# Gate stage of the feed-forward block: ScalarE rounding, magnitude and sigmoid steps, and the VectorE max and product steps, interleaved across units

A Trainium2 kernel in raw Bass, reviewed for correctness before it was run.

## The reference

~~~python
import numpy as np
import jax
import jax.numpy as jnp
def _softmax(x, axis=-1):
    return jax.nn.softmax(x, axis=axis)
def _gelu(x):
    return jax.nn.gelu(x, approximate=True)
def _silu(x):
    return jax.nn.silu(x)
def _sigmoid(x):
    return jax.nn.sigmoid(x)
def _layernorm(x, axis=-1, eps=1e-05):
    m = jnp.mean(x, axis=axis, keepdims=True)
    v = jnp.var(x, axis=axis, keepdims=True)
    return (x - m) / jnp.sqrt(v + eps)
def _scatter_add(tgt, idx, src, axis=0):
    return tgt.at[idx].add(src)
def _segment_sum(src, seg, n):
    return jax.ops.segment_sum(src, seg, n)
kernel_name = 'mk_flamingo_gated_d1_seqx_r4_c33102'
def setup_inputs(seed: int=0):
    np.random.seed(seed)
    _w = jnp.asarray
    def _rec_inputs():
        import jax
        import jax.numpy as jnp
        _rk = jax.random.key(seed)
        x = 7.22e-05 + 1 * jax.random.normal(jax.random.fold_in(_rk, 1), (4, 1024, 256), jnp.float32)
        _lenS = 1024 - jax.random.randint(jax.random.fold_in(_rk, 7), (4,), 0, max(1, 1024 // 4) + 1, jnp.int32)
        _lenS2 = 154 - jax.random.randint(jax.random.fold_in(_rk, 8), (4,), 0, max(1, 154 // 4) + 1, jnp.int32)
        _ctx_1024P = jax.random.normal(jax.random.fold_in(_rk, 11), (4, 16, 256), jnp.float32)
        _ctx_1024c = jax.random.dirichlet(jax.random.fold_in(_rk, 511), 0.3 * jnp.ones((16,), jnp.float32), (4, 154))
        _ctx_1024t = jnp.einsum('bsk,bkd->bsd', _ctx_1024c, _ctx_1024P)
        _ctx_1024t = _ctx_1024t * jax.lax.rsqrt(jnp.mean(jnp.square(_ctx_1024t)) + 1e-12) * 0.953939
        ctx_1024 = -0.000514642 + 1.00011 * (_ctx_1024t + 0.3 * jax.random.normal(jax.random.fold_in(_rk, 611), (4, 154, 256), jnp.float32))
        _g = jax.random.normal(jax.random.fold_in(_rk, 9001), (2, 1), jnp.float32)
        _g = jnp.sign(_g) * jnp.maximum(jnp.abs(_g), 1.0) + (_g == 0) * 1.0
        g_xattn = _g[0]
        g_ffn = _g[1]
        return (x, ctx_1024, g_xattn, g_ffn)
    x, ctx_1024, g_xattn, g_ffn = _rec_inputs()
    def _L0_xattn_setup():
        import jax, jax.numpy as jnp
        import numpy as np
        B, L_ENC, L_DEC, D = (16, 128, 128, 256)
        key = jax.random.key(seed)
        k1, k2, k3, k4, k5, k6 = jax.random.split(key, 6)
        encoder_hc = jax.random.normal(k1, (B, L_ENC, D), dtype=jnp.float32)
        decoder_hq = jax.random.normal(k2, (B, L_DEC, D), dtype=jnp.float32)
        w_sim = jax.random.normal(k3, (3 * D,), dtype=jnp.float32) * 0.02
        b_sim = jax.random.normal(k4, (1,), dtype=jnp.float32) * 0.02
        W_qv = jax.random.normal(k5, (4 * D, D), dtype=jnp.float32) * 0.02
        b_qv = jax.random.normal(k6, (D,), dtype=jnp.float32) * 0.02
        return {'encoder_hc': encoder_hc, 'decoder_hq': decoder_hq, 'w_sim': w_sim, 'b_sim': b_sim, 'W_qv': W_qv, 'b_qv': b_qv}
    _L0_xattn_all = _L0_xattn_setup()
    _L0_xattn_in = {k: v for k, v in _L0_xattn_all.items() if k in ('w_sim', 'b_sim', 'W_qv', 'b_qv')}
    del _L0_xattn_all
    def _L0_ffn_setup():
        import jax, jax.numpy as jnp
        import numpy as np
        BLOCK = 32
        W_BITS = 4
        ACT_BITS = 16
        def act_qdq(x):
            qmax = 2.0 ** (ACT_BITS - 1) - 1.0
            scale = jnp.maximum(jnp.max(jnp.abs(x)) / qmax, 1e-12)
            return jnp.clip(jnp.round(x / scale), -qmax - 1.0, qmax) * scale
        def fixed_qdq_u16(x):
            scale = 1.0 / 65536.0
            return jnp.clip(jnp.round(x / scale), 0.0, 65535.0) * scale
        def lpbq_dequant(w):
            O, I = w.shape
            qmax = 2.0 ** (W_BITS - 1) - 1.0
            wb = w.reshape(O, I // BLOCK, BLOCK)
            s = jnp.maximum(jnp.max(jnp.abs(wb), axis=-1, keepdims=True) / qmax, 1e-12)
            wq = jnp.clip(jnp.round(wb / s), -qmax - 1.0, qmax) * s
            return wq.reshape(O, I)
        key = jax.random.key(seed)
        k1, k2, k3, k4 = jax.random.split(key, 4)
        B, S, H, I = (2, 1024, 256, 768)
        x = jax.random.normal(k1, (B, S, H), jnp.float32)
        w_gate = jax.random.normal(k2, (I, H), jnp.float32) * 0.02
        w_up = jax.random.normal(k3, (I, H), jnp.float32) * 0.02
        w_down = jax.random.normal(k4, (H, I), jnp.float32) * 0.02
        return {'x': x, 'w_gate': w_gate, 'w_up': w_up, 'w_down': w_down}
    _L0_ffn_all = _L0_ffn_setup()
    _L0_ffn_in = {k: v for k, v in _L0_ffn_all.items() if k in ('w_gate', 'w_up', 'w_down')}
    del _L0_ffn_all
    return {'x': x, 'ctx_1024': ctx_1024, 'g_xattn': g_xattn, 'g_ffn': g_ffn, 'L0_xattn_w_sim': _L0_xattn_in['w_sim'], 'L0_xattn_b_sim': _L0_xattn_in['b_sim'], 'L0_xattn_W_qv': _L0_xattn_in['W_qv'], 'L0_xattn_b_qv': _L0_xattn_in['b_qv'], 'L0_ffn_w_gate': _L0_ffn_in['w_gate'], 'L0_ffn_w_up': _L0_ffn_in['w_up'], 'L0_ffn_w_down': _L0_ffn_in['w_down']}
def reference(x, ctx_1024, g_xattn, g_ffn, L0_xattn_w_sim, L0_xattn_b_sim, L0_xattn_W_qv, L0_xattn_b_qv, L0_ffn_w_gate, L0_ffn_w_up, L0_ffn_w_down):
    import jax
    import jax.numpy as jnp
    def _L0_xattn_ref(encoder_hc, decoder_hq, w_sim, b_sim, W_qv, b_qv):
        import jax, jax.numpy as jnp
        import numpy as np
        B, L_ENC, L_DEC, D = (16, 128, 128, 256)
        d = encoder_hc.shape[-1]
        w1, w2, w3 = (w_sim[:d], w_sim[d:2 * d], w_sim[2 * d:])
        Sim = (encoder_hc @ w1)[:, :, None] + (decoder_hq @ w2)[:, None, :] + jnp.einsum('bid,bjd->bij', encoder_hc * w3, decoder_hq) + b_sim[0]
        A = jax.nn.softmax(Sim, axis=2)
        hq_hat = jnp.einsum('bij,bjd->bid', A, decoder_hq)
        Batt = jax.nn.softmax(jnp.max(Sim, axis=2), axis=1)
        hc_bar = jnp.einsum('bi,bid->bd', Batt, encoder_hc)[:, None, :]
        hc_hat = jnp.broadcast_to(hc_bar, encoder_hc.shape)
        feats = jnp.concatenate([encoder_hc, hq_hat, encoder_hc * hq_hat, encoder_hc * hc_hat], axis=-1)
        hcq = feats @ W_qv + b_qv
        return hcq
    def _L0_ffn_ref(x, w_gate, w_up, w_down):
        import jax, jax.numpy as jnp
        import numpy as np
        BLOCK = 32
        W_BITS = 4
        ACT_BITS = 16
        def act_qdq(x):
            qmax = 2.0 ** (ACT_BITS - 1) - 1.0
            scale = jnp.maximum(jnp.max(jnp.abs(x)) / qmax, 1e-12)
            return jnp.clip(jnp.round(x / scale), -qmax - 1.0, qmax) * scale
        def fixed_qdq_u16(x):
            scale = 1.0 / 65536.0
            return jnp.clip(jnp.round(x / scale), 0.0, 65535.0) * scale
        def lpbq_dequant(w):
            O, I = w.shape
            qmax = 2.0 ** (W_BITS - 1) - 1.0
            wb = w.reshape(O, I // BLOCK, BLOCK)
            s = jnp.maximum(jnp.max(jnp.abs(wb), axis=-1, keepdims=True) / qmax, 1e-12)
            wq = jnp.clip(jnp.round(wb / s), -qmax - 1.0, qmax) * s
            return wq.reshape(O, I)
        x = act_qdq(x)
        up = act_qdq(x @ lpbq_dequant(w_up).T)
        gate = act_qdq(x @ lpbq_dequant(w_gate).T)
        sig = fixed_qdq_u16(jax.nn.sigmoid(gate))
        gate = act_qdq(gate * sig)
        o = act_qdq(gate * up)
        return o @ lpbq_dequant(w_down).T
    x = x + jnp.tanh(g_xattn[0]) * _L0_xattn_ref(_layernorm(x, axis=-1), ctx_1024, L0_xattn_w_sim, L0_xattn_b_sim, L0_xattn_W_qv, L0_xattn_b_qv)
    x = x + jnp.tanh(g_ffn[0]) * _L0_ffn_ref(_layernorm(x, axis=-1), L0_ffn_w_gate, L0_ffn_w_up, L0_ffn_w_down)
    return x
_drawn_inputs = setup_inputs
def setup_inputs(seed=0):
    import zlib
    import numpy as np
    out = dict(_drawn_inputs(seed))
    spreads = {}
    factors = {'L0_xattn_b_qv': 3.707}
    for name, (base, spread) in spreads.items():
        noise = np.random.default_rng([zlib.crc32(name.encode()), seed]).standard_normal(out[name].shape)
        drawn = base * np.exp(spread * noise) if base else spread * noise
        out[name] = jnp.asarray(drawn.astype(out[name].dtype))
    for name, factor in factors.items():
        out[name] = (out[name] * factor).astype(out[name].dtype)
    return out
~~~

## The kernel before

This version passed the check below.

Parts that the change does not touch are left out, as marked.

~~~python
from contextlib import ExitStack
import concourse.bass as bass
from concourse import mybir
from concourse.alu_op_type import AluOpType as ALU
F32 = mybir.dt.float32
F32R = mybir.dt.float32r
F16 = mybir.dt.float16
BF16 = mybir.dt.bfloat16
I16 = mybir.dt.int16
U16 = mybir.dt.uint16
I32 = mybir.dt.int32
ACT = mybir.ActivationFunctionType
AX = mybir.AxisListType
RMAX = bass.bass_isa.ReduceOp.max
ds = bass.ds
P = 128
B, S, D = 4, 1024, 256
J = 154
JP = J // 2
FF = 768
KD = D // P
KF = FF // P
TOK = B * S
TB = S // P
NP = TB // 2
PT = 2 * P
HALF = TOK // 2
NU = 2 * KF
CH = 512
NC = TOK // CH
CD = 256
ND = TOK // CD
SLOTS = 4
QB = 32
NB = FF * D // P // QB
WE = FF * D // P
QMAX = 32767.0
EPS = 1e-12
LN_EPS = 1e-5
COLS = 320
W_SCALE = 2.0 ** 11
def build(nc, x, ctx, g_xattn, g_ffn, w_sim, b_sim, w_qv, b_qv, w_gate, w_up, w_down, out):
    x1_dram = nc.dram_tensor("x1_scratch", (TOK, D), F32, kind="Internal").ap()
# ... lines 44 to 50 left out
    def place(where, name, shape, dt, size_of={F32: 4, F32R: 4, I32: 4, F16: 2, BF16: 2, I16: 2, U16: 2}):
# ... lines 52 to 57 left out
        return nc.alloc_sbuf_tensor_at(name, shape, dt, offset=at)
    r_hid = region(KF * TOK * 4)
    r_sgn = region(KF * TOK * 2)
    r_x = region(2 * KD * TOK * 2)
    r_wg = region(2 * KD * FF * 2)
    r_wu = region(2 * KD * FF * 2)
    r_wd = region(2 * KF * D * 2)
    r_tmp = region(12288)
    r_own = region(512 + 1280)
# ... lines 67 to 71 left out
    def col(n=1):
        used[0] += n
        assert used[0] <= COLS
        return cols[:, used[0] - n:used[0]]
    hid = place(copy_of(r_hid), "hid", [P, KF, TOK], F32)
    gq = place(copy_of(r_sgn), "gq", [P, KF, TOK], I16)
    a = copy_of(r_x)
    xh = place(a, "xh", [P, KD, TOK], F16)
# ... lines 80 to 86 left out
    a = copy_of(r_wd)
    wdh = place(a, "wdh", [P, KF, D], F16)
    wdl = place(a, "wdl", [P, KF, D], F16)
    a = copy_of(r_tmp)
    ag = place(a, "ag", [P, 2, HALF], I16)
# ... lines 92 to 94 left out
    pq = [place(a, "pq0", [P, HALF], I16), place(copy_of(r_wg), "pq1", [P, HALF], I16)]
    oq = place(copy_of(r_tmp), "oq", [P, 2, KF, CD], I16)
    a = copy_of(r_x)
    oh = place(a, "oh", [P, 2, KF, CD], F16)
    ol = place(a, "ol", [P, 2, KF, CD], F16)
    xo = place([r_wg[0], r_wu[1]], "xo", [P, SLOTS, CD // P, D], F32)
    a = copy_of(r_sgn)
# ... lines 102 to 159 left out
    ymx = col(B * NP)
    gmx, umx, pmx, omx = col(NU), col(NU), col(NU), col(NU)
    c_m1, c_ngm, c_es, c_rs, c_hc = col(), col(), col(), col(), col(KD)
    c_t2 = col(2)
# ... lines 164 to 166 left out
    c_loc, c_all = col(5), col(5)
    c_sx, c_ix, c_kg, c_kgq, c_ku, c_kuq = (col() for _ in range(6))
    c_sg, c_rg, c_cg, c_kp, c_kpq = (col() for _ in range(5))
    c_su, c_ru, c_cu, c_sp, c_rp, c_cp = (col() for _ in range(6))
    c_ko, c_so, c_ro, c_co, c_ft, c_fin = (col() for _ in range(6))
    SUM = P + D + 8
    ps = [nc.alloc_psum_tensor(f"ps{i}", [P, 4, 512], F32) for i in range(2)]
# ... lines 174 to 183 left out
    with ExitStack() as stack:
        def sem(name):
            return stack.enter_context(nc.semaphore(name))
# ... lines 187 to 204 left out
        wchain, wmax_rdy, wall_rdy, wq_rdy, wqi_rdy, wqf_rdy, wn_rdy, wt_ps, wth_rdy, wt_rdy = map(
            sem, ("wchain", "wmax_rdy", "wall_rdy", "wq_rdy", "wqi_rdy", "wqf_rdy", "wn_rdy", "wt_ps", "wth_rdy", "wt_rdy"))
        loc_rdy, all_rdy, chain, scales = map(sem, ("loc_rdy", "all_rdy", "chain", "scales"))
        xqi_rdy, xh_rdy, xq_rdy, unit_ps, gm_done = map(sem, ("xqi_rdy", "xh_rdy", "xq_rdy", "unit_ps", "gm_done"))
        half_free = [sem("half0_free"), sem("half1_free")]
        gq_rdy, ag_rdy, sig_rdy, sq_rdy, p_rdy, pq_rdy, au_rdy, o_rdy = map(
            sem, ("gq_rdy", "ag_rdy", "sig_rdy", "sq_rdy", "p_rdy", "pq_rdy", "au_rdy", "o_rdy"))
        oqa_rdy, sgn_rdy, oqs_rdy, oh_rdy, os_rdy, dn_ps, fin_rdy = map(
            sem, ("oqa_rdy", "sgn_rdy", "oqs_rdy", "oh_rdy", "os_rdy", "dn_ps", "fin_rdy"))
# ... lines 214 to 224 left out
        def w_seen(m, q):
            return w_banks[m][q] if m == 2 else w_banks[m][q].rearrange("p (k n) -> p k n", k=KD)
        def ge(eng, s, n):
            if not isinstance(n, int) or n > 0:
                eng.wait_ge(s, n)
# ... lines 230 to 232 left out
        def _(sp):
# ... lines 234 to 244 left out
            sp.dma_start(wr[:, 2, :].rearrange("p (k n) -> p k n", n=FF),
                         w_down.rearrange("(k p) n -> p k n", p=P)).then_inc(wffn_in, 16)
            with sp.Fori(1, B) as b:
                sp.wait_ge(cxT_ps, b)
                sp.wait_ge(cx_rdy, b)
                sp.dma_start(cx[:], ctx_v[ds(b, 1)].rearrange("b p k d -> p (b k) d")).then_inc(cx_in, 16)
            with sp.Fori(0, B) as b:
                sp.wait_ge(x1_rdy, b * NP + NP)
                sp.dma_start(x1_v[:, ds(b * TB, TB), :], xa[:, ds(b * TB, TB), :]).then_inc(x1_out, 16)
            sp.wait_ge(x1_out, 16 * B)
            sp.wait_ge(unit_ps, 3 * NU)
            sp.wait_ge(o_rdy, NU)
            for i in range(SLOTS):
                sp.dma_start(xo[:, i], x1_v[:, 2 * i:2 * i + 2, :]).then_inc(xo_in[i], 16)
            def store(g, i):
                sp.wait_ge(fin_rdy, g * SLOTS + i + 1)
                sp.dma_start(out_v[:, ds((g * SLOTS + i) * 2, 2), :], xo[:, i]).then_inc(out_out[i], 16)
            with sp.Fori(0, ND // SLOTS - 1) as g:
                for i in range(SLOTS):
                    store(g, i)
# ... lines 265 to 271 left out
        def _(pool):
# ... lines 273 to 292 left out
            def y_std(f, s):
                pool.wait_ge(vp2_done, f * NP + s + 1)
                ge(pool, y_rdy, f * NP + s)
                pool.tensor_tensor(rstd2, vp2, mhalf[:, 0:2], ALU.pow).then_inc(rstd2_rdy, 1)
            def weight_q(m, i):
# ... lines 298 to 328 left out
            scores(0, False)
            with pool.Fori(1, B) as b:
                product(b - 1, 0)
                context_k(b)
# ... lines 333 to 344 left out
        def _(pe):
# ... lines 346 to 353 left out
            def turn_context(b):
                pe.wait_ge(cx_in, 16 * b + 16)
                ge(pe, hTf_rdy, b * NP)
                for k in range(2):
                    for d in range(KD):
# ... lines 359 to 377 left out
            def project(f, s):
                pe.wait_ge(hql_rdy, f * 4 + (s // 2) * 2 + 2)
                pe.wait_ge(prl_rdy, f * 4 + (s // 2) * 2 + 2)
                ge(pe, x1_rdy, f * NP + max(s - 1, 0))
                for t in range(2):
                    q = slice(s * PT + t * P, s * PT + (t + 1) * P)
# ... lines 384 to 390 left out
            def turn_y(f, s):
                pe.wait_ge(y_rdy, f * NP + s + 1)
                ge(pe, yT_rdy, f * NP + s)
                for d in range(KD):
                    for t in range(2):
# ... lines 396 to 398 left out
            def score(b, s):
                pe.wait_ge(htl_rdy, b * NP + s + 1)
                if s == 0:
                    pe.wait_ge(cp_rdy, b + 1)
                    ge(pe, hc_rdy, b)
                elif s == 1:
                    ge(pe, pf_rdy, b * 4)
                else:
                    pe.wait_ge(sc_rdy, b * NP + s - 1)
# ... lines 408 to 412 left out
            def turn_a(b, s):
                pe.wait_ge(a_rdy, b * NP + s + 1)
                ge(pe, at_rdy, b * NP + s)
                for k in range(2):
                    for t in range(2):
# ... lines 418 to 420 left out
            def attend(b, hf, d):
                if hf == 0 and d == 1:
                    pe.wait_ge(sc_rdy, b * NP + NP)
                if d == 0:
                    pe.wait_ge(at_rdy, b * NP + 2 * hf + 2)
                    pe.wait_ge(cx_rdy, b + 1)
                ge(pe, pf_rdy, b * 4 + (hf * 2 - 1 + d if hf else 0))
                mm = three(hq_bank[d], [(cxh[0:JP, k, d * P:(d + 1) * P], cxl[0:JP, k, d * P:(d + 1) * P],
                                         ath[hf][0:JP, k, :], atl[hf][0:JP, k, :]) for k in range(2)])
# ... lines 430 to 484 left out
            scores(0, False)
            with pe.Fori(1, B) as b:
                summary(b - 1, True)
                scores(b, True)
# ... lines 489 to 515 left out
            def hidden(wh, wl, done, passed):
                with pe.Fori(0, KF) as k:
                    for hf in range(2):
                        pe.wait_ge(half_free[hf], k + 1 + done)
                        for q in range(4):
                            c = 4 * hf + q
# ... lines 522 to 529 left out
            hidden(wgh, wgl, 0, 0)
            hidden(wuh, wul, KF, 1)
            hidden(wuh, wul, 2 * KF, 2)
            def down(c, par):
                pe.wait_ge(os_rdy, c + 1)
                ge(pe, fin_rdy, c - 1)
                for t in range(CD // P):
                    q = slice(t * P, (t + 1) * P)
                    mm = three(ps[par][:, 0, t * D:(t + 1) * D],
                               [(oh[:, par, k, q], ol[:, par, k, q], wdh[:, k, :], wdl[:, k, :]) for k in range(KF)])
                mm.then_inc(dn_ps, 1)
            for i in range(SLOTS):
                if i < 2:
                    pe.wait_ge(half_free[i], 3 * KF + 1)
                down(i, i % 2)
            with pe.Fori(1, ND // SLOTS) as g:
                for i in range(SLOTS):
                    down(g * SLOTS + i, i % 2)
        @block.scalar
        def _(act):
# ... lines 550 to 556 left out
            def turned_h(b, s):
                act.wait_ge(hT_ps, b * NP + s + 1)
                ge(act, pf_rdy, 4 * b)
                act.activation(hTf[:, :, s * PT:(s + 1) * PT], tb_bank.rearrange("p (d n) -> p d n", d=KD),
                               ACT.Copy).then_inc(hTf_rdy, 1)
# ... lines 562 to 584 left out
            def turned_a(b, s):
                act.wait_ge(at_ps, b * NP + s + 1)
                ge(act, hq_ps, 4 * b)
                act.activation(ath[s // 2][0:JP, :, (s % 2) * PT:(s % 2 + 1) * PT],
                               ab_bank[0:JP, :].rearrange("p (k n) -> p k n", k=2), ACT.Copy).then_inc(ath_rdy, 1)
# ... lines 590 to 598 left out
            def turned_context(b):
                act.wait_ge(cxT_ps, b + 1)
                ge(act, cbi_ps, b)
                ge(act, cpf_rdy, b)
                act.activation(cxT[:], tb_bank[:, 0:2 * J].rearrange("p (d j) -> p d j", d=KD), ACT.Copy).then_inc(cxT_rdy, 1)
            def context_v(b):
                ge(act, hq_ps, 4 * b)
                act.wait_ge(cx_in, 16 * b + 16)
                act.activation(cxh[:], cx[:], ACT.Copy).then_inc(cxh_rdy, 1)
            def norm_x(b, s):
                act.wait_ge(nmr_rdy, b + 1)
                ge(act, hrow_ps, b)
                for t in range(2 * s, 2 * s + 2):
                    a_ = act.activation(h[:, t, :], xa[:, ds(b * TB + t, 1), :].rearrange("p a d -> p (a d)"), ACT.Identity,
                                        bias=nmr[:, t:t + 1], scale=rstd[:, t:t + 1])
                a_.then_inc(h_rdy, 1)
            def context_k(b):
                ge(act, cp_rdy, b)
                act.wait_ge(cxT_rdy, b + 1)
                for d in range(KD):
# ... lines 619 to 621 left out
                act.wait_ge(cpf_rdy, b + 1)
                ge(act, sc_ps, NP * b)
                act.activation(cph[:], cpf[:], ACT.Copy).then_inc(cph_rdy, 1)
            def scores(b, proj):
# ... lines 626 to 640 left out
                        act.activation(wr[:, ds(b - 1, 1), :].rearrange("p a n -> p (a n)"), wqi[:], ACT.Copy).then_inc(wqf_rdy, 1)
                    if s >= 1:
                        exps(b, s - 1)
                        normed(b, s - 1)
                    if proj and s >= 1:
                        turned_y(f, s - 1)
                exps(b, NP - 1)
                normed(b, NP - 1)
                act.wait_ge(ngm_rdy, b + 1)
                act.activation(eb, rm, ACT.Exp, bias=c_ngm, accum_out=c_es).then_inc(eb_rdy, 1)
                turned_a(b, NP - 2)
                attended(b, 0, 0)
                if proj:
                    turned_y(f, NP - 1)
            def summary(b, more):
                if more:
                    turned_context(b + 1)
                attended(b, 0, 1)
                turned_a(b, NP - 1)
                for d in range(KD):
                    product(b, 0, d)
                if more:
                    context_k(b + 1)
                attended(b, 1, 0)
                act.wait_ge(wef_rdy, b + 1)
                act.activation(weh[:], wef[:], ACT.Copy).then_inc(weh_rdy, 1)
                product(b, 1, 0)
                attended(b, 1, 1)
                if more:
                    norm_x(b + 1, 0)
                product(b, 1, 1)
                if more:
                    context_v(b + 1)
            turned_context(0)
            context_v(0)
            norm_x(0, 0)
            context_k(0)
            scores(0, False)
            with act.Fori(1, B) as b:
                summary(b - 1, True)
                scores(b, True)
            summary(B - 1, False)
            f = B - 1
            def turned_w(m):
                for q in range(3):
                    act.wait_ge(wt_ps, 3 * m + q + 1)
                    act.activation(w_part(m, q, 0), w_seen(m, q), ACT.Copy).then_inc(wth_rdy, 1)
            for s in range(NP):
                if s >= 1:
                    turned_y(f, s - 1)
                if s < 2:
                    turned_w(s)
            turned_w(2)
            turned_y(f, NP - 1)
            act.wait_ge(scales, 1)
            for c in range(NC):
                ge(act, xq_rdy, c - 1)
                act.activation(xqi[:, c % 2], yT[:, :, c * CH:(c + 1) * CH], ACT.Copy, scale=c_ix).then_inc(xqi_rdy, 1)
            act.wait_ge(x1_out, 16 * B)
            with act.Fori(0, KF) as k:
                for hf in range(2):
                    act.wait_ge(unit_ps, k * 2 + hf + 1)
                    act.activation(unit(hid, k, hf), ps_half(hf), ACT.Copy).then_inc(half_free[hf], 1)
            act.preload_act_table(ACT.Sigmoid)
            act.wait_ge(scales, 2)
            def gate_steps(k, hf):
                gate_values(k, hf)
                gate_sigmoid(k, hf)
            def gate_values(k, hf):
                u = k * 2 + hf
                act.activation(unit(gq, k, hf), unit(hid, k, hf), ACT.Copy, scale=c_cg).then_inc(gq_rdy, 1)
                ge(act, p_rdy, u - 1)
                plain(act)
                act.activation(ag[:, hf, :], unit(hid, k, hf), ACT.Abs, scale=c_cg).then_inc(ag_rdy, 1)
            def gate_sigmoid(k, hf):
                u = k * 2 + hf
                act.wait_ge(gq_rdy, u + 1)
                act.wait_ge(ag_rdy, u + 1)
                plain(act)
                act.activation(unit(hid, k, hf), unit(gq, k, hf), ACT.Sigmoid, scale=c_sg).then_inc(sig_rdy, 1)
            def up_steps(k, hf):
                u = k * 2 + hf
                ge(act, o_rdy, u - 1)
                act.activation(pq[hf][:], unit(hid, k, hf), ACT.Copy, scale=c_cp).then_inc(pq_rdy, 1)
                act.wait_ge(unit_ps, 2 * NU + u + 1)
                plain(act)
                act.activation(au[:, hf, :], ps_half(hf), ACT.Abs, scale=c_cu).then_inc(au_rdy, 1)
            for hf in range(2):
                gate_steps(0, hf)
            with act.Fori(1, KF - 1) as k:
                for hf in range(2):
                    gate_steps(k, hf)
            def first_up(u):
                act.wait_ge(scales, 3)
                act.wait_ge(unit_ps, 2 * NU + u + 1)
                act.wait_ge(p_rdy, NU - 1 + u)
                act.activation(au[:, u, :], ps_half(u), ACT.Abs, scale=c_cu).then_inc(au_rdy, 1)
            gate_steps(KF - 1, 0)
            gate_steps(KF - 1, 1)
            for u in range(2):
                first_up(u)
            act.wait_ge(scales, 4)
            for u in range(2):
                act.activation(pq[u][:], hid[:, 0, u * HALF:(u + 1) * HALF], ACT.Copy, scale=c_cp).then_inc(pq_rdy, 1)
            with act.Fori(1, KF) as k:
                for hf in range(2):
                    up_steps(k, hf)
            act.wait_ge(scales, 5)
            def product_q(c, par):
                ge(act, os_rdy, c - 1)
                act.activation(oq[:, par], hid[:, :, ds(c * CD, CD)], ACT.Copy, scale=c_co).then_inc(oqa_rdy, 1)
            for i in range(SLOTS):
                product_q(i, i % 2)
            with act.Fori(1, ND // SLOTS) as g:
                for i in range(SLOTS):
                    product_q(g * SLOTS + i, i % 2)
        @block.vector
        def _(dve):
            done = [0]
            def link(ins):
                done[0] += 1
                ins.then_inc(chain, 1)
                dve.wait_ge(chain, done[0])
            def stats(b, lo, hi):
                if lo == 0:
                    ge(dve, mv_done, b)
                for t in range(lo, hi):
                    i_ = dve.bn_stats(st[:, t, :], xa[:, ds(b * TB + t, 1), :].rearrange("p a d -> p (a d)"))
                i_.then_inc(bn_done, 1)
            def row_stats(b):
                ge(dve, h_rdy, b * NP)
                dve.wait_ge(bn_done, 2 * b + 2)
                plain(dve)
                for t in range(TB):
                    i_ = dve.bn_aggr(mv[:, t, :], st[:, t, :])
                i_.then_inc(mv_done, 1)
                dve.wait_ge(mv_done, b + 1)
                dve.tensor_scalar(rstd, mv[:, :, 1], LN_EPS, None, ALU.add).then_inc(vp_done, 1)
            def row_shift(b):
                dve.wait_ge(rstd_rdy, b + 1)
                dve.scalar_tensor_tensor(nmr, mv[:, :, 0], -1.0, rstd, ALU.mult, ALU.mult).then_inc(nmr_rdy, 1)
            def context_bias(b):
                dve.wait_ge(cbi_ps, b + 1)
                dve.tensor_scalar(cbi[:], tb_bank[:, 2 * J:3 * J], c_bs, None, ALU.add).then_inc(cbi_rdy, 1)
            def scored(b, s):
                n = b * NP + s
                dve.wait_ge(sc_ps, n + 1)
                dve.wait_ge(cbi_rdy, b + 1)
                ge(dve, at_ps, n - 1)
                plain(dve)
                for t in range(2):
                    i_ = dve.tensor_tensor_reduce(sc[:, s % 2, t, :], s_bank[s % 2][:, t * J:(t + 1) * J], cbi[:], 1.0,
                                                  -3.4e38, ALU.add, ALU.max, rm[:, 2 * s + t:2 * s + t + 1])
                i_.then_inc(sc_rdy, 1)
                dve.wait_ge(sc_rdy, n + 1)
                dve.tensor_scalar(nm[:, 2 * s:2 * s + 2], rm[:, 2 * s:2 * s + 2], -1.0, None, ALU.mult).then_inc(nm_rdy, 1)
            def normed(b, s):
                dve.wait_ge(exp_rdy, b * NP + s + 1)
                dve.reciprocal(ri[:, 2 * s:2 * s + 2], rs[:, 2 * s:2 * s + 2]).then_inc(ri_rdy, 1)
            def turned_a(b, s):
                dve.wait_ge(ath_rdy, b * NP + s + 1)
                q = slice((s % 2) * PT, (s % 2 + 1) * PT)
                dve.tensor_tensor(atl[s // 2][0:JP, :, q], ab_bank[0:JP, :].rearrange("p (k n) -> p k n", k=2),
                                  ath[s // 2][0:JP, :, q].bitcast(F32), ALU.subtract).then_inc(at_rdy, 1)
            def attended(b, hf, d):
# ... lines 806 to 808 left out
                dve.tensor_tensor(hql[:, d, q], hq_bank[d], hqh[:, d, q].bitcast(F32), ALU.subtract).then_inc(hql_rdy, 1)
                ge(dve, prl_rdy, n - 1 if hf else b * 4)
                dve.tensor_tensor(pf[:, d, :], hq_bank[d], hTf[:, d, q], ALU.mult).then_inc(pf_rdy, 1)
            def residual(f, s):
# ... lines 813 to 829 left out
                dve.wait_ge(mv2_done, n + 1)
                dve.tensor_scalar(vp2, mv2[:, :, 1], LN_EPS, None, ALU.add).then_inc(vp2_done, 1)
            def norm_x1(f, s):
                n = f * NP + s
                dve.wait_ge(rstd2_rdy, n + 1)
                ge(dve, yT_ps, f * NP + max(s - 1, 0))
                for t in range(2):
                    i_ = dve.tensor_scalar(yb[:, s % 2, t, :], xa[:, ds(f * TB + 2 * s + t, 1), :].rearrange("p a d -> p (a d)"),
                                           mv2[:, t, 0:1], rstd2[:, t:t + 1], ALU.subtract, ALU.mult)
                i_.then_inc(y_rdy, 1)
            def max_y(f, s):
                n = f * NP + s
                dve.wait_ge(y_rdy, n + 1)
                dve.tensor_reduce(ymx[:, ds(n, 1)], yb[:, s % 2].rearrange("p t d -> p (t d)"), AX.X, ALU.max,
                                  apply_absolute_value=True).then_inc(ym_done, 1)
            WL = 7
# ... lines 846 to 848 left out
            def weight_scales(m):
                ge(dve, wn_rdy, m)
                wlink(m, 0, dve.tensor_reduce(wsc[:], wr[:, ds(m, 1), :].rearrange("p a (n k) -> p (a n) k", k=QB),
                                              AX.X, ALU.max, apply_absolute_value=True))
                wlink(m, 1, dve.tensor_scalar(wsc[:], wsc[:], 1.0 / 7.0, EPS, ALU.mult, ALU.max))
                wlink(m, 2, dve.tensor_reduce(c_sm, wsc[:], AX.X, ALU.max))
                dve.reciprocal(wri[:], wsc[:]).then_inc(wmax_rdy, 1)
            def weight_unit(m):
                dve.wait_ge(wall_rdy, m + 1)
                wlink(m, 3, dve.tensor_scalar(c_pw.bitcast(I32), c_sa.bitcast(I32), 0x7F800000, None, ALU.bitwise_and))
                wlink(m, 4, dve.reciprocal(c_wt, c_pw))
                wlink(m, 5, dve.tensor_scalar(c_dn[:, ds(m, 1)], c_pw, 1.0 / W_SCALE, None, ALU.mult))
                wlink(m, 6, dve.tensor_scalar(wsc[:], wsc[:], c_wt, W_SCALE, ALU.mult, ALU.mult))
            def weight_values(m):
                dve.wait_ge(wq_rdy, 2 * m + 2)
                wm = wr[:, ds(m, 1), :].rearrange("p a n -> p (a n)")
                dve.tensor_scalar(wqi[:], wm, 7.0, -8.0, ALU.min, ALU.max).then_inc(wqi_rdy, 1)
            def weight_parts(m):
                for q in range(3):
                    dve.wait_ge(wth_rdy, 3 * m + q + 1)
                    dve.tensor_tensor(w_part(m, q, 1), w_seen(m, q), w_part(m, q, 0), ALU.subtract).then_inc(wt_rdy, 1)
            def scores(b, proj):
# ... lines 871 to 891 left out
                scored(b, NP - 1)
                dve.tensor_reduce(c_m1, rm, AX.X, ALU.max).then_inc(m1_rdy, 1)
                dve.wait_ge(m1_rdy, b + 1)
                dve.tensor_scalar(diag[:], ident[:], c_m1, None, ALU.mult).then_inc(diag_rdy, 1)
                normed(b, NP - 1)
                dve.wait_ge(m_ps, b + 1)
                dve.tensor_reduce(c_ngm, sb_bank[:, 0:P], AX.X, ALU.max, negate=True).then_inc(ngm_rdy, 1)
                turned_a(b, NP - 2)
                attended(b, 0, 0)
            def summary(b, more):
# ... lines 902 to 907 left out
                dve.wait_ge(hrow_ps, b + 1)
                dve.reciprocal(c_rs, sb_bank[:, SUM:SUM + 1]).then_inc(crs_rdy, 1)
                dve.tensor_copy(hrow[0:1, :], sb_bank[0:1, P:P + D]).then_inc(hrow_rdy, 1)
                if more:
                    stats(b + 1, TB // 2, TB)
                dve.wait_ge(crs_rdy, b + 1)
                dve.wait_ge(hc_ps, b + 1)
                dve.tensor_scalar(c_hc, sb_bank[:, SUM + 1:SUM + 1 + KD], c_rs, None, ALU.mult).then_inc(hc_rdy, 1)
                dve.wait_ge(hc_rdy, b + 1)
                for d in range(KD):
# ... lines 918 to 935 left out
            for d in range(KD):
                dve.tensor_scalar(w2b[:, d, :], ones[:], wcol[:, KD + d:KD + d + 1], None, ALU.mult).then_inc(w2b_rdy, 1)
            dve.wait_ge(ident_rdy, 1)
            dve.wait_ge(tanh_rdy, 1)
            link(dve.tensor_copy(c_bs, f_bank[0][:, D + 2:D + 3]))
            context_bias(0)
            row_shift(0)
            dve.tensor_scalar(tgb[:], f_bank[0][:, 0:D], c_tx, None, ALU.mult).then_inc(tgb_rdy, 1)
            scores(0, False)
            dve.wait_ge(xr_in, 16 * (B - 1))
            dve.wait_ge(wffn_in, 48)
            with dve.Fori(1, B) as b:
                summary(b - 1, True)
                scores(b, True)
            summary(B - 1, False)
            f = B - 1
            for s in range(NP):
                residual(f, s)
                norm_x1(f, s)
                max_y(f, s)
                if s < 2:
                    weight_parts(s)
            def largest(n, counts, m):
                dve.wait_ge(*counts)
                dve.tensor_reduce(c_loc[:, n:n + 1], m, AX.X, ALU.max).then_inc(loc_rdy, 1)
            def overall(n):
                dve.wait_ge(all_rdy, n + 1)
                return c_all[:, n:n + 1]
            largest(0, (ym_done, B * NP), ymx)
            v = overall(0)
            link(dve.tensor_scalar(c_sx, v, 1.0 / QMAX, EPS, ALU.mult, ALU.max))
            dve.reciprocal(c_ix, c_sx).then_inc(scales, 1)
            dve.wait_ge(yT_rdy, B * NP)
            dve.tensor_scalar(c_kg, c_sx, c_dn[:, 0:1], None, ALU.mult).then_inc(half_free[0], 1)
            for c in range(NC):
                if c == NC // 2:
                    weight_parts(2)
                    dve.tensor_scalar(c_ku, c_sx, c_dn[:, 1:2], None, ALU.mult).then_inc(half_free[1], 1)
                dve.wait_ge(xqi_rdy, c + 1)
                n = slice(c * CH, (c + 1) * CH)
                dve.tensor_copy(xh[:, :, n], xqi[:, c % 2]).then_inc(xh_rdy, 1)
                dve.wait_ge(xh_rdy, c + 1)
                dve.tensor_tensor(xl[:, :, n], xqi[:, c % 2], xh[:, :, n], ALU.subtract).then_inc(xq_rdy, 1)
            dve.wait_ge(half_free[0], 1)
            dve.wait_ge(half_free[1], 1)
            dve.tensor_scalar(c_kgq, c_kg, 1.0 / QMAX, None, ALU.mult)
            dve.tensor_scalar(c_kuq, c_ku, 1.0 / QMAX, None, ALU.mult)
            link(dve.tensor_scalar(c_ft, c_tf, c_dn[:, 2:3], None, ALU.mult))
            with dve.Fori(0, KF) as k:
                for hf in range(2):
                    dve.wait_ge(half_free[hf], k + 2)
                    dve.tensor_reduce(gmx[:, ds(k * 2 + hf, 1)], unit(hid, k, hf), AX.X, ALU.max,
                                      apply_absolute_value=True).then_inc(gm_done, 1)
            largest(1, (gm_done, NU), gmx)
            v = overall(1)
            link(dve.tensor_scalar(c_sg, v, c_kgq, EPS, ALU.mult, ALU.max))
            link(dve.reciprocal(c_rg, c_sg))
            dve.tensor_scalar(c_cg, c_rg, c_kg, None, ALU.mult).then_inc(scales, 1)
            link(dve.tensor_scalar(c_kp, c_sg, 1.0 / 65536.0, None, ALU.mult))
            link(dve.tensor_scalar(c_kpq, c_kp, 1.0 / QMAX, None, ALU.mult))
            def up_max(u):
                dve.wait_ge(unit_ps, NU + u + 1)
                dve.tensor_reduce(umx[:, u:u + 1], ps_half(u % 2), AX.X, ALU.max,
                                  apply_absolute_value=True).then_inc(half_free[u % 2], 1)
            def gated(u):
                k, hf = u // 2, u % 2
                dve.wait_ge(sig_rdy, u + 1)
                ge(dve, p_rdy, u)
                dve.tensor_scalar(sq[:], hid[:, k, hf * HALF:(hf + 1) * HALF], 65536.0, None, ALU.mult).then_inc(sq_rdy, 1)
                dve.wait_ge(sq_rdy, u + 1)
                dve.wait_ge(ag_rdy, u + 1)
                dve.tensor_tensor_reduce(hid[:, k, hf * HALF:(hf + 1) * HALF], ag[:, hf, :], sq[:], 1.0, 0.0,
                                         ALU.mult, ALU.max, pmx[:, u:u + 1]).then_inc(p_rdy, 1)
            up_max(0)
            for u in range(1, NU):
                up_max(u)
                if u < NU - 1:
                    gated(u - 1)
            dve.wait_ge(half_free[1], 2 * KF + 1)
            largest(2, (half_free[0], 2 * KF + 1), umx)
            gated(NU - 2)
            v = overall(2)
            link(dve.tensor_scalar(c_su, v, c_kuq, EPS, ALU.mult, ALU.max))
            link(dve.reciprocal(c_ru, c_su))
            dve.tensor_scalar(c_cu, c_ru, c_ku, None, ALU.mult).then_inc(scales, 1)
            def product_sign(u):
                k, hf = u // 2, u % 2
                g_ = gq[:, k, hf * HALF:(hf + 1) * HALF]
                dve.wait_ge(au_rdy, u + 1)
                dve.tensor_tensor(g_.bitcast(BF16), g_, ps_half(hf), ALU.mult).then_inc(half_free[hf], 1)
            def product_max(u):
                k, hf = u // 2, u % 2
                dve.wait_ge(au_rdy, u + 1)
                dve.wait_ge(pq_rdy, u + 1)
                dve.tensor_tensor_reduce(hid[:, k, hf * HALF:(hf + 1) * HALF], pq[hf][:], au[:, hf, :], 1.0, 0.0,
                                         ALU.mult, ALU.max, omx[:, u:u + 1]).then_inc(o_rdy, 1)
            gated(NU - 1)
            largest(3, (p_rdy, NU), pmx)
            product_sign(0)
            v = overall(3)
            link(dve.tensor_scalar(c_sp, v, c_kpq, EPS, ALU.mult, ALU.max))
            link(dve.reciprocal(c_rp, c_sp))
            dve.tensor_scalar(c_cp, c_rp, c_kp, None, ALU.mult).then_inc(scales, 1)
            link(dve.tensor_scalar(c_ko, c_su, c_sp, None, ALU.mult))
            for u in range(NU):
                if 0 < u < NU - 1:
                    product_sign(u)
                product_max(u)
            largest(4, (o_rdy, NU), omx)
            v = overall(4)
            link(dve.tensor_scalar(c_so, v, c_ko, 1.0 / QMAX, ALU.mult, ALU.mult))
            link(dve.tensor_scalar(c_so, c_so, EPS, None, ALU.max))
            link(dve.reciprocal(c_ro, c_so))
            dve.tensor_scalar(c_co, c_ro, c_ko, None, ALU.mult).then_inc(scales, 1)
            link(dve.tensor_scalar(c_fin, c_so, c_ft, None, ALU.mult))
            dve.wait_ge(half_free[0], 3 * KF + 1)
            def signed(c, par):
                sg = gq[:, :, ds(c * CD, CD)].bitcast(BF16)
                dve.tensor_scalar(sg, sg, 1.0, -1.0, ALU.min, ALU.max).then_inc(sgn_rdy, 1)
                dve.wait_ge(oqa_rdy, c + 1)
                dve.wait_ge(sgn_rdy, c + 1)
                dve.tensor_tensor(oq[:, par], oq[:, par], sg, ALU.mult).then_inc(oqs_rdy, 1)
                dve.wait_ge(oqs_rdy, c + 1)
                ge(dve, dn_ps, c - 1)
                dve.tensor_copy(oh[:, par], oq[:, par]).then_inc(oh_rdy, 1)
                dve.wait_ge(oh_rdy, c + 1)
                dve.tensor_tensor(ol[:, par], oq[:, par], oh[:, par], ALU.subtract).then_inc(os_rdy, 1)
            def final(g, i):
                dve.wait_ge(dn_ps, g * SLOTS + i + 1)
                dve.wait_ge(xo_in[i], g * 16 + 16)
                y_ = xo[:, i].rearrange("p t d -> p (t d)")
                dve.scalar_tensor_tensor(y_, ps[i % 2][:, 0, :], c_fin, y_, ALU.mult, ALU.add).then_inc(fin_rdy, 1)
            for i in range(SLOTS):
                signed(i, i % 2)
                if i == 0:
                    product_sign(NU - 1)
                    dve.wait_ge(half_free[1], 3 * KF + 1)
                if i >= 1:
                    final(0, i - 1)
            with dve.Fori(1, ND // SLOTS) as g:
                for i in range(SLOTS):
                    signed(g * SLOTS + i, i % 2)
                    if i == 0:
                        final(g - 1, SLOTS - 1)
                    else:
                        final(g, i - 1)
            final(ND // SLOTS - 1, SLOTS - 1)
_INS = ["x", "ctx_1024", "g_xattn", "g_ffn", "L0_xattn_w_sim", "L0_xattn_b_sim", "L0_xattn_W_qv", "L0_xattn_b_qv",
        "L0_ffn_w_gate", "L0_ffn_w_up", "L0_ffn_w_down"]
def kernel(**inputs):
    import numpy as _np
    import concourse.bacc as _bacc
    from concourse.bass_utils import run_bass_kernel_spmd as _run
    nc = _bacc.Bacc("TRN2", target_bir_lowering=False, num_devices=1)
    arrays, args = {}, []
    for name in _INS:
        v = _np.ascontiguousarray(inputs[name])
        arrays[f"in_{name}"] = v
        args.append(nc.dram_tensor(f"in_{name}", v.shape, mybir.dt.from_np(v.dtype), kind="ExternalInput").ap())
    out = nc.dram_tensor("out_dram", (B, S, D), F32, kind="ExternalOutput").ap()
# ... lines 1096 to 1099 left out
~~~

## The change

The change removes same-engine stalls in the gate phase. On ScalarE the three gate steps become `gate_int`, `gate_abs` and `gate_sigmoid`, staggered so that another unit's work sits between a step and the step that waits for its completion. On VectorE `gated` is split into the sigmoid quantisation and `gated_max`, with `up_max(u + 2)` between them to cover the wait on `sq_rdy`. The up-projection scale chain moves inside the loop, so its cross-partition reduction on GpSimd runs behind the last gate units.

~~~diff
--- before.py
+++ after.py
@@ -702,15 +702,12 @@
                     act.wait_ge(unit_ps, k * 2 + hf + 1)
                     act.activation(unit(hid, k, hf), ps_half(hf), ACT.Copy).then_inc(half_free[hf], 1)
             act.preload_act_table(ACT.Sigmoid)
             act.wait_ge(scales, 2)
-            def gate_steps(k, hf):
-                gate_values(k, hf)
-                gate_sigmoid(k, hf)
-            def gate_values(k, hf):
-                u = k * 2 + hf
+            def gate_int(k, hf):
                 act.activation(unit(gq, k, hf), unit(hid, k, hf), ACT.Copy, scale=c_cg).then_inc(gq_rdy, 1)
-                ge(act, p_rdy, u - 1)
+            def gate_abs(k, hf):
+                ge(act, p_rdy, k * 2 + hf - 1)
                 plain(act)
                 act.activation(ag[:, hf, :], unit(hid, k, hf), ACT.Abs, scale=c_cg).then_inc(ag_rdy, 1)
             def gate_sigmoid(k, hf):
                 u = k * 2 + hf
@@ -724,20 +721,26 @@
                 act.activation(pq[hf][:], unit(hid, k, hf), ACT.Copy, scale=c_cp).then_inc(pq_rdy, 1)
                 act.wait_ge(unit_ps, 2 * NU + u + 1)
                 plain(act)
                 act.activation(au[:, hf, :], ps_half(hf), ACT.Abs, scale=c_cu).then_inc(au_rdy, 1)
-            for hf in range(2):
-                gate_steps(0, hf)
-            with act.Fori(1, KF - 1) as k:
-                for hf in range(2):
-                    gate_steps(k, hf)
+            gate_int(0, 0)
+            gate_abs(0, 0)
+            gate_int(0, 1)
+            gate_sigmoid(0, 0)
+            gate_abs(0, 1)
+            with act.Fori(1, KF) as k:
+                gate_int(k, 0)
+                gate_sigmoid(k - 1, 1)
+                gate_abs(k, 0)
+                gate_int(k, 1)
+                gate_sigmoid(k, 0)
+                gate_abs(k, 1)
+            gate_sigmoid(KF - 1, 1)
             def first_up(u):
                 act.wait_ge(scales, 3)
                 act.wait_ge(unit_ps, 2 * NU + u + 1)
                 act.wait_ge(p_rdy, NU - 1 + u)
                 act.activation(au[:, u, :], ps_half(u), ACT.Abs, scale=c_cu).then_inc(au_rdy, 1)
-            gate_steps(KF - 1, 0)
-            gate_steps(KF - 1, 1)
             for u in range(2):
                 first_up(u)
             act.wait_ge(scales, 4)
             for u in range(2):
@@ -1001,24 +1004,30 @@
                 k, hf = u // 2, u % 2
                 dve.wait_ge(sig_rdy, u + 1)
                 ge(dve, p_rdy, u)
                 dve.tensor_scalar(sq[:], hid[:, k, hf * HALF:(hf + 1) * HALF], 65536.0, None, ALU.mult).then_inc(sq_rdy, 1)
+            def gated_max(u):
+                k, hf = u // 2, u % 2
                 dve.wait_ge(sq_rdy, u + 1)
                 dve.wait_ge(ag_rdy, u + 1)
                 dve.tensor_tensor_reduce(hid[:, k, hf * HALF:(hf + 1) * HALF], ag[:, hf, :], sq[:], 1.0, 0.0,
                                          ALU.mult, ALU.max, pmx[:, u:u + 1]).then_inc(p_rdy, 1)
             up_max(0)
-            for u in range(1, NU):
-                up_max(u)
-                if u < NU - 1:
-                    gated(u - 1)
-            dve.wait_ge(half_free[1], 2 * KF + 1)
-            largest(2, (half_free[0], 2 * KF + 1), umx)
-            gated(NU - 2)
-            v = overall(2)
-            link(dve.tensor_scalar(c_su, v, c_kuq, EPS, ALU.mult, ALU.max))
-            link(dve.reciprocal(c_ru, c_su))
-            dve.tensor_scalar(c_cu, c_ru, c_ku, None, ALU.mult).then_inc(scales, 1)
+            up_max(1)
+            for u in range(NU):
+                gated(u)
+                if u + 2 < NU:
+                    up_max(u + 2)
+                if u == NU - 2:
+                    v = overall(2)
+                    link(dve.tensor_scalar(c_su, v, c_kuq, EPS, ALU.mult, ALU.max))
+                    link(dve.reciprocal(c_ru, c_su))
+                    dve.tensor_scalar(c_cu, c_ru, c_ku, None, ALU.mult).then_inc(scales, 1)
+                gated_max(u)
+                if u == NU - 3:
+                    dve.wait_ge(half_free[1], 2 * KF + 1)
+                    largest(2, (half_free[0], 2 * KF + 1), umx)
+            largest(3, (p_rdy, NU), pmx)
             def product_sign(u):
                 k, hf = u // 2, u % 2
                 g_ = gq[:, k, hf * HALF:(hf + 1) * HALF]
                 dve.wait_ge(au_rdy, u + 1)
~~~

## The check

The check is the build for the chip, then a run in the instruction-level simulator with its race detector on. The run must end, and the outputs must be finite and agree with the reference within bounds. The ways it can end:

A. it passes
B. a data race: two accesses to the same memory (SBUF, PSUM or DRAM) that nothing orders, a PSUM bank conflict among them
C. a semaphore race: a wait that different increments can meet, or an increment or clear that is not ordered with a wait and can change what the wait sees
D. deadlock or hang: instructions wait on each other for ever, whether the build finds the cycle, the simulator stops, or the run times out
E. NaN or inf turns up in an output or on the way
F. wrong values: finite, but they differ from the reference by more than the check allows
G. a read of memory that was never written or still holds another tile's data, or an access out of bounds
H. the build refuses the kernel: no space, an operand or instruction that the hardware rules do not allow, or a check of the builder such as low-precision accumulation
I. the chip stops the program with an error

## The review, before the run

**ScalarE order and counts.** In trip k, `gate_sigmoid(k - 1, 1)` waits for `gq_rdy` and `ag_rdy` at 2k. `gate_abs(k - 1, 1)` was issued before it, so both counts are reachable. `gate_sigmoid(k, 0)` waits for 2k+1 on both, after `gate_int(k, 0)` and `gate_abs(k, 0)`. Both readers of a `hid` unit therefore finish before sigmoid overwrites it. The peeled ends give 12 increments each of `gq_rdy`, `ag_rdy` and `sig_rdy`. Safe.

**`ag` reuse.** `gate_abs(k, 0)` waits for `p_rdy` ≥ 2k-1, which is `gated_max(2k-2)`, the last reader of `ag[:, 0]`. That needs sigmoid 2k-2, already issued. `gate_abs(k, 1)` waits for 2k and needs `gate_sigmoid(k - 1, 1)`, also already issued. There is no cycle.

**VectorE loop.** `gated(u)` waits for `p_rdy` ≥ u before it rewrites `sq`, and `gated_max(u)` waits for `sq_rdy` ≥ u+1. `up_max` runs once for each of 0 to 11. Each `half_free` reaches 1+6+6 = 13 = `2 * KF + 1` by u = 9, where `largest(2, ...)` waits for it. PE never waits on the gate steps, so `up_max(u + 2)` cannot block the chain. Safe.

**`scales`.** Value 3 is now published at u = 10 and value 4 still comes from `c_cp`. `first_up` waits for `p_rdy` 11 and 12 before writing `au`. Safe.

**End of the VectorE loop: the place to trust least.** The new loop covers every unit, including `gated(NU - 1)` and `gated_max(NU - 1)`, and is followed by a new `largest(3, (p_rdy, NU), pmx)`. The diff does not touch the old lines after the definition of `product_max`:

`gated(NU - 1)`
`largest(3, (p_rdy, NU), pmx)`
`product_sign(0)`

Both calls therefore run a second time.

The repeated `gated(11)` passes its waits (`sig_rdy` 12, `p_rdy` 11). It reads `hid` unit 11, which now holds the product, and writes a meaningless `sq`. The first `largest(3)` already waited for `p_rdy` 12, so this is ordered. No later VectorE step reads `sq`, so this alone is harmless.

The repeated `largest(3)` is not harmless. `largest` writes `c_loc[:, n:n + 1]` and increments `loc_rdy`. GpSimd's consumer is among the omitted lines. Five columns in `c_loc` and `c_all`, together with `dve.wait_ge(all_rdy, n + 1)`, imply that it waits for `loc_rdy` ≥ n+1, reduces column n and increments `all_rdy`.

| step | `loc_rdy` after | what GpSimd may do |
|---|---|---|
| `largest(0)` to `largest(2)` | 3 | columns 0 to 2 |
| `largest(3)`, new | 4 | read column 3 |
| `largest(3)`, old line | 5 | read column 4 |
| `largest(4)` | 6 | nothing new |

After count 4 GpSimd reads `c_loc[:, 3:4]`. Meanwhile VectorE goes straight through the spare `gated(11)` and rewrites the same column. The only VectorE wait on that read is `v = overall(3)`, which comes after the second write. Nothing orders the read and the write. Writing the same value does not remove the conflict.

Count 5 then releases GpSimd for column 4 before any `omx` exists. Its read is unordered with the later write by `largest(4, (o_rdy, NU), omx)`. `overall(4)` could then accept a maximum taken from an unset or stale column, which would spoil `c_so`, `c_co` and `c_fin`. The column-3 conflict comes earlier in the program.

**Other checks.** Register expressions such as `k - 1` follow existing use. Shapes, dtypes and activation functions are unchanged. PSUM reads keep their `unit_ps` and `half_free` handshakes. Apart from the leftover calls, the numerics are unchanged.

Chances: A 3%, B 80%, C 3%, D 2%, E 3%, F 4%, G 4%, H 1%, I 0%.

Forecast: B.

## The result

The version failed with a data race.

~~~text
RaceCondition: Single-core race (core 0)
WRITE(cols_50) without proper synchronization with prior op WRITE(cols_50) which is DVE instruction #536, but this WRITE is only synchronized with DVE instructions through #535.
Prior Instruction I-3277 : DVE TensorReduce wait:S[p_rdy]>=12 out=[dt.float32@cols_50_set+171:[[320, 128], [1, 1]]] in=[dt.float32@cols_50_set+128:[[320, 128], [1, 12]]] op=AluOpType.max axis=AxisListType.X  update:S[loc_rdy]++1
Current Instruction I-3282 : DVE TensorReduce wait:S[p_rdy]>=12 out=[dt.float32@cols_50_set+171:[[320, 128], [1, 1]]] in=[dt.float32@cols_50_set+128:[[320, 128], [1, 12]]] op=AluOpType.max axis=AxisListType.X  update:S[loc_rdy]++1
~~~

## The repair

A later version passed the same check. Against the failing version:

~~~diff
--- before.py
+++ after.py
@@ -1032,20 +1032,18 @@
                 g_ = gq[:, k, hf * HALF:(hf + 1) * HALF]
                 dve.wait_ge(au_rdy, u + 1)
                 dve.tensor_tensor(g_.bitcast(BF16), g_, ps_half(hf), ALU.mult).then_inc(half_free[hf], 1)
             def product_max(u):
                 k, hf = u // 2, u % 2
                 dve.wait_ge(au_rdy, u + 1)
                 dve.wait_ge(pq_rdy, u + 1)
                 dve.tensor_tensor_reduce(hid[:, k, hf * HALF:(hf + 1) * HALF], pq[hf][:], au[:, hf, :], 1.0, 0.0,
                                          ALU.mult, ALU.max, omx[:, u:u + 1]).then_inc(o_rdy, 1)
-            gated(NU - 1)
-            largest(3, (p_rdy, NU), pmx)
             product_sign(0)
             v = overall(3)
             link(dve.tensor_scalar(c_sp, v, c_kpq, EPS, ALU.mult, ALU.max))
             link(dve.reciprocal(c_rp, c_sp))
             dve.tensor_scalar(c_cp, c_rp, c_kp, None, ALU.mult).then_inc(scales, 1)
             link(dve.tensor_scalar(c_ko, c_su, c_sp, None, ALU.mult))
             for u in range(NU):
                 if 0 < u < NU - 1:
                     product_sign(u)
~~~

## Why

**The fault.** The change moved the last unit's gate work into the new VectorE loop, `for u in range(NU):`, which runs `gated(u)` and `gated_max(u)` for u = 0 to 11. Directly after the loop it added `largest(3, (p_rdy, NU), pmx)`. The old copies of that tail stayed where they were, below the definitions of `product_sign` and `product_max`:

`gated(NU - 1)`
`largest(3, (p_rdy, NU), pmx)`

Defining functions issues nothing. VectorE therefore gets this order:

1. `gated_max(11)` raises `p_rdy` to 12.
2. The first `largest(3)` waits for `p_rdy` 12, reduces `pmx` into `c_loc[:, 3:4]` and increments `loc_rdy`.
3. The spare `gated(11)` waits for `sig_rdy` 12 and `p_rdy` 11, both already met, and writes `sq`.
4. The second `largest(3)` waits again for `p_rdy` 12 and writes the same column.

The second reduction's wait proves VectorE's work only up to `gated_max(11)`. It says nothing about the first reduction, whose completion appears in `loc_rdy`. VectorE never waits on `loc_rdy` in the lines shown. The later wait, `v = overall(3)`, comes after the second write.

The tool states the same thing. Both instructions are `TensorReduce` over 12 columns at offset 128, with `wait:S[p_rdy]>=12`, `update:S[loc_rdy]++1` and output column 171. Only `largest(3)` fits that. The prior write is `DVE instruction #536`, while the current one is synchronised `through #535`. That agrees with #535 being `gated_max(11)`, the VectorE instruction issued just before the first reduction; the numbering itself is an inference.

Sharing an engine does not order the pair for this checker. The kernel's own `link` helper follows that rule: it increments `chain` and waits on it after each instruction.

**The repair.** It deletes the two leftover lines and nothing else. Deleting the second `largest(3, (p_rdy, NU), pmx)` removes the reported conflict, because `c_loc[:, 3:4]` is again written once. It also returns `loc_rdy` to one increment per column, five in all. This is a cure.

Deleting `gated(NU - 1)` removes a wasted instruction that the message does not concern. Its read of `hid` and its write of `sq` were already ordered by the first reduction's wait for `p_rdy` 12, and the tool passed over it. Removing only the second `largest(3)` would probably satisfy the check too (not run).

A wait on `loc_rdy` ≥ 4 between the two reductions would remove the reported pair but leave the sixth increment in place (not run).

The staggered ScalarE steps, the split of `gated`, the placement of `up_max(u + 2)` and the moved `overall(2)` chain all remain in the version that passed. They have nothing to do with the failure.

**Not settled.** The message shows one conflict only. GpSimd's use of `loc_rdy`, `c_loc` and `all_rdy` is among the left-out lines. Whether its read of column 3 also conflicted, or the extra count released column 4 too early, is not shown.

## On a chip

The reported pair alone would probably do no harm, since both reductions read the same finished `pmx` and write the same value to the same column. The extra `loc_rdy` increment, the fifth, could do harm: if GpSimd counts one increment per column, it could reduce column 4 before `omx` exists and spoil `c_so`, `c_co` and `c_fin`. This rests on the shown code and on an inference about left-out GpSimd lines; no chip run is shown.

## The review in hindsight

The forecast was right, and so was the place. The deciding step was comparing the new loop's range with lines outside the diff: "Both calls therefore run a second time." The review also judged the spare `gated(11)` ordered, which fits the tool passing over it.

There is one gap: it did not name the pair of accesses that the tool reported. The pair it did name is not disproved. It put the conflict between GpSimd's read of `c_loc[:, 3:4]` and VectorE's second write, and wrote "Nothing orders the read and the write." The tool reported VectorE's two writes against each other.

The reported pair could be proved from printed lines alone. `largest` waits only through `dve.wait_ge(*counts)`, here `p_rdy` 12, and the first reduction reports to `loc_rdy`. The review argued instead through a GpSimd consumer that it had to infer. It noted that VectorE "goes straight through the spare `gated(11)`" but did not ask whether VectorE itself had waited for its own earlier write.

## What to carry to other kernels

When a change moves calls into a loop, list every remaining call of the moved helpers, including those below intervening function definitions, and check that each index is issued once. For a repeated call, ask which semaphore reports the first copy's completion and whether the second copy waits for it, directly or through something that follows it. Here two VectorE writes of the same bytes were a race to this checker because no wait covered the first one's completion, even though they would store the same value. The Trainium skill's page "VectorE: DVE Perf Modes" likewise warns that the pipeline drain between two vector instructions does not make a same-engine read after a write safe.
